# A change to a kernel

A Trainium2 kernel in raw Bass for eight cores. Each change is traced through the code before it is run; then its result is given, and at the end why.

## The inputs

From the reference program:

~~~python
kernel_name = 'mk_recurrent_d1_jaxref_1024_5ef590'
def setup_inputs(seed: int = 0):
    np.random.seed(seed)
    _w = jnp.asarray
    def _L0_attn_setup():
        import jax, jax.numpy as jnp
        import numpy as np
        B, L, D = (32, 2048, 1024)
        key = jax.random.key(seed)
        ks = jax.random.split(key, 6)
        x = jax.random.normal(ks[0], (B, L, D), dtype=jnp.float32)
        lam0 = jax.random.uniform(ks[1], (D,), minval=0.7, maxval=0.9, dtype=jnp.float32)
        lambda_log = jnp.log(lam0)
        gamma = jnp.ones((D,), dtype=jnp.float32)
        scale = 1.0 / np.sqrt(D)
        W_in = jax.random.normal(ks[2], (D, D), dtype=jnp.float32) * scale
        b_in = jnp.zeros((D,), dtype=jnp.float32)
        W_out = jax.random.normal(ks[3], (D, D), dtype=jnp.float32) * scale
        b_out = jnp.zeros((D,), dtype=jnp.float32)
        return {'x': x, 'lambda_log': lambda_log, 'gamma': gamma, 'W_in': W_in, 'b_in': b_in, 'W_out': W_out, 'b_out': b_out}
    _L0_attn_in = _L0_attn_setup()
    def _L0_ffn_setup():
        import jax, jax.numpy as jnp
        import numpy as np
        DIM = 1024
        HIDDEN = 3072
        SCALE = 1.0 / 127.0
        def _dequant(w_int, dtype):
            return w_int.astype(dtype) * jnp.asarray(SCALE, dtype)
        key = jax.random.key(seed)
        k_x, k_g, k_u, k_d = jax.random.split(key, 4)
        x = jax.random.normal(k_x, (4, 2048, DIM), dtype=jnp.float32)
        w_gate = jax.random.randint(k_g, (HIDDEN, DIM), -127, 128, dtype=jnp.int32)
        w_up = jax.random.randint(k_u, (HIDDEN, DIM), -127, 128, dtype=jnp.int32)
        w_down = jax.random.randint(k_d, (DIM, HIDDEN), -127, 128, dtype=jnp.int32)
        return {'x': x, 'w_gate': w_gate, 'w_up': w_up, 'w_down': w_down}
    _L0_ffn_in = _L0_ffn_setup()
    _d = {
        "L0_attn_x": _L0_attn_in["x"],
        "L0_attn_lambda_log": _L0_attn_in["lambda_log"],
        "L0_attn_gamma": _L0_attn_in["gamma"],
        "L0_attn_W_in": _L0_attn_in["W_in"],
        "L0_attn_b_in": _L0_attn_in["b_in"],
        "L0_attn_W_out": _L0_attn_in["W_out"],
        "L0_attn_b_out": _L0_attn_in["b_out"],
        "L0_ffn_w_gate": _L0_ffn_in["w_gate"],
        "L0_ffn_w_up": _L0_ffn_in["w_up"],
        "L0_ffn_w_down": _L0_ffn_in["w_down"],
    }
    _x0 = _d["L0_attn_x"]
    _d["L0_attn_x"] = jax.random.normal(jax.random.fold_in(jax.random.key(seed), 1), (2, 16384, 1024), dtype=_x0.dtype)
    del _x0
    return _d
~~~

## The kernel

This version passes the check below. Lines that stand in the diff are not repeated here, as marked.

~~~python
import contextlib
import numpy as np
import ml_dtypes
import concourse.bass as bass
import concourse.mybir as mybir
from concourse.bass_utils import run_bass_kernel_spmd
F32 = mybir.dt.float32
F16 = mybir.dt.float16
BF16 = mybir.dt.bfloat16
AF = mybir.ActivationFunctionType
ALU = mybir.AluOpType
D = 1024
H = 3072
T = 512
# ... lines 15 to 40 stand in the diff
    out_h = nc.dram_tensor("out", [NT * T, D], F32, kind="ExternalOutput").ap()
    ctx = contextlib.ExitStack()
# ... lines 43 to 61 stand in the diff
    sq6 = sb("sq6", [128, 6], F32)
    rstd6 = sb("rstd6", [128, 6], F32)
    negmr6 = sb("negmr6", [128, 6], F32)
    lam_sb = sb("lam_sb", [128, NK], F32)
    ll_sb = sb("ll_sb", [128, NK], F32)
    gam_sb = sb("gam_sb", [128, NK], F32)
    bin_sb = sb("bin_sb", [128, NK], F32)
    bgam_sb = sb("bgam_sb", [128, NK], F32)
    mask_sb = sb("mask_sb", [128, 1], F32)
    ident_sb = sb("ident_sb", [128, 128], F16)
    eps_sb = sb("eps_sb", [128, 1], F32)
    dummy_sb = sb("dummy_sb", [128, 1], F32)
    xw = xbuf[0]
    xnw = xbuf[0][:, 2 * D:3 * D].bitcast(F16)
    xnwT = s_sb[:, 0:NK * WARM].bitcast(F16)
    guw = s_sb[:, NK * WARM:2 * NK * WARM]
    pb = [ctx.enter_context(nc.psum_tensor(f"pb{i}", [128, 512], F32))
          for i in range(8)]
    pbh = [p[:, :].bitcast(F16) for p in pb]
    sem = lambda name: ctx.enter_context(nc.semaphore(name))
# ... lines 82 to 108 stand in the diff
    n_carry = lambda k: k + 1
    def width(k):
        return WARM if k == 0 else T
    def wait_x(eng, k):
        if k == 0:
            eng.wait_ge(s_xw, 16)
        elif k >= 2:
            eng.wait_ge(s_x[k % 2], 16 * (k // 2))
    def x_src(k):
        r0 = WARM + (k - 1) * T
        return xe[r0:r0 + T, :].rearrange("(j p) c -> p j c", p=128)
    def x_dst(k):
        return xbuf[k % 2][:, :].rearrange("p (j c) -> p j c", c=D)
    def tensor_prog(eng):
        def transpose_first():
            for j in range(4):
# ... lines 125 to 149 stand in the diff
                elif k == 1:
# ... lines 151 to 200 stand in the diff
                    eng.wait_ge(s_sev, n_s(k, b - 2))
                for kc in range(NK):
                    if b == 0:
                        eng.wait_ge(s_scan, n_u(k, kc))
                    ins = eng.matmul(
                        pb[b % 2][:, 0:512],
                        hTb[:, kc * T + m * 128:kc * T + m * 128 + 128],
                        woutT[:, kc * D + n * 512:kc * D + n * 512 + 512],
                        start=(kc == 0), stop=(kc == NK - 1))
                ins.then_inc(s_s, 1)
        def down(k, b):
            m, n = b // 2, b % 2
            if k >= 2:
                eng.wait_ge(s_dsilu, n_b(k - 1, b))
            if b < 2:
                eng.wait_ge(s_sev, n_s(k, 6 + b))
            for c in range(NHC):
# ... lines 218 to 242 stand in the diff
    def scalar_prog(eng):
        def sqrt(k, j, w):
            eng.wait_ge(s_aggr, n_stat(k, j))
            if k >= 2:
                eng.wait_ge(s_rstd, n_stat(k, j) - 1)
            a = 4 if k == 0 else j
            eng.activation(sq6[:, a:a + w], mv[:, 2 * a + 1:2 * (a + w):2], AF.Sqrt,
                           bias=eps_sb[:, 0:1]).then_inc(s_sqrt, 1)
        def ln_apply(k, j):
            eng.wait_ge(s_rstd, n_stat(k, j))
            if k == 1:
                eng.wait_ge(s_x1[j], 16)
            else:
                wait_x(eng, k)
            if k >= 2:
                eng.wait_ge(s_sev, n_s(k - 1, 2 * j + 1))
            a = 4 + j if k == 0 else j
            dst = xnw if k == 0 else xnb
            eng.activation(
                dst[:, j * D:(j + 1) * D], xbuf[k % 2][:, j * D:(j + 1) * D],
                AF.Identity, bias=negmr6[:, a:a + 1],
# ... lines 264 to 279 stand in the diff
            dst = guw if k == 0 else guT
# ... lines 281 to 316 stand in the diff
        eng.activation(dummy_sb[:, :], eps_sb[:, :], AF.Silu)
        tr_evict()
# ... lines 319 to 336 stand in the diff
                sqrt(k + 1, 0, 4)
                for j in range(4):
                    ln_apply(k + 1, j)
                    transpose(k + 1, j)
            eng.activation(dummy_sb[:, :], eps_sb[:, :], AF.Silu)
# ... lines 342 to 353 stand in the diff
            eng.drain()
            for i in range(w):
                ins = eng.bn_aggr(mv[:, 2 * (a + i):2 * (a + i) + 2],
                                  st[:, (j + i) * 12:(j + i + 1) * 12])
            ins.then_inc(s_aggr, 1)
        def rstd(k, j, w):
            a = 4 if k == 0 else j
            eng.wait_ge(s_sqrt, n_stat(k, j))
            eng.reciprocal(rstd6[:, a:a + w], sq6[:, a:a + w])
            eng.drain()
            eng.scalar_tensor_tensor(
                negmr6[:, a:a + w], mv[:, 2 * a:2 * (a + w):2], -1.0,
                rstd6[:, a:a + w], ALU.mult, ALU.mult).then_inc(s_rstd, 1)
# ... lines 367 to 373 stand in the diff
            eng.wait_ge(s_gu, n_u(k, ec))
            init = 0.0 if k == 0 else carry[:, ec:ec + 1]
            eng.tensor_tensor_scan(
                buf[:, ec * tw:(ec + 1) * tw],
                lam_sb[:, ec:ec + 1].broadcast_to([128, tw]),
                buf[:, ec * tw:(ec + 1) * tw],
                init, ALU.mult, ALU.add).then_inc(s_scan, 1)
        def save_carry(k):
            tw = width(k)
            buf = guw if k == 0 else guT[:, :]
            last = buf.rearrange("p (e t) -> p e t", t=tw)[:, :, tw - 1]
            eng.drain()
            if k == 0:
                eng.tensor_scalar_mul(carry[:, :], last, mask_sb[:, 0:1]).then_inc(s_carry, 1)
# ... lines 388 to 399 stand in the diff
            eng.wait_ge(s_r, n_r(k, m))
            eng.tensor_tensor(
                s_sb[:, m * D + n * 512:m * D + n * 512 + 512],
# ... lines 403 to 456 stand in the diff
                eng.drain()
                eng.tensor_add(xbuf[k % 2][:, blk], xbuf[k % 2][:, blk],
                               gslab[3][:, 256:512]).then_inc(s_comb_v, 1)
    def sync_prog(eng):
        for j in range(4):
# ... lines 462 to 473 stand in the diff
        eng.dma_start(out_h[rows, 0:512], xbuf[p][:, 3 * D:3 * D + 512]).then_inc(s_fin, 16)
        eng.wait_ge(s_comb, n_b(NT, 7))
        eng.wait_ge(s_comb_v, 1)
# ... lines 477 to 490 stand in the diff
            i = BORD.index(b)
            w = 256 if k == NT and b == 7 else 512
            blk = slice(m * D + n * 512, m * D + n * 512 + w)
            eng.wait_ge(s_dsilu, n_b(k, b))
            eng.tensor_mul(gslab[i % 4][:, 0:w], gslab[i % 4][:, 0:w], s_sb[:, blk])
            eng.drain()
            eng.tensor_add(xbuf[p][:, blk], xbuf[p][:, blk],
                           gslab[i % 4][:, 0:w]).then_inc(s_comb, 1)
            eng.drain()
        for j in range(4):
            eng.wait_ge(s_x1[j], 16)
# ... lines 502 to 527 stand in the diff
        eng.wait_ge(s_out[0], 64 * (NT // 2) - 16)
        eng.wait_ge(s_out[1], 64 * (NT // 2))
    with nc.Block() as block:
        @block.tensor
        def _(eng):
            tensor_prog(eng)
        @block.vector
        def _(eng):
            vector_prog(eng)
        @block.scalar
        def _(eng):
            scalar_prog(eng)
        @block.sync
        def _(eng):
            sync_prog(eng)
        @block.gpsimd
        def _(eng):
            gpsimd_prog(eng)
    ctx.close()
    return nc
def make_in_maps(inputs):
    x = np.ascontiguousarray(np.asarray(inputs["L0_attn_x"], dtype=np.float32))
    lam_log = np.asarray(inputs["L0_attn_lambda_log"], dtype=np.float32)
    gamma = np.asarray(inputs["L0_attn_gamma"], dtype=np.float32)
    w_in = np.asarray(inputs["L0_attn_W_in"], dtype=np.float32)
    b_in = np.asarray(inputs["L0_attn_b_in"], dtype=np.float32)
    w_out = np.asarray(inputs["L0_attn_W_out"], dtype=np.float32)
    b_out = np.asarray(inputs["L0_attn_b_out"], dtype=np.float32)
    wg = np.asarray(inputs["L0_ffn_w_gate"])
    wu = np.asarray(inputs["L0_ffn_w_up"])
    wd = np.asarray(inputs["L0_ffn_w_down"])
    def rows_of_partitions(w):
# ... lines 560 to 568 stand in the diff
        "wgu_t": np.ascontiguousarray(gu).astype(np.float16),
        "wd_t": rows_of_partitions(wd.T).astype(ml_dtypes.bfloat16),
        "ll": np.ascontiguousarray(lam_log.reshape(NK, 128).T),
        "gam": np.ascontiguousarray(gamma.reshape(NK, 128).T),
        "bin": np.ascontiguousarray(b_in.reshape(NK, 128).T),
        "bout": np.ascontiguousarray(b_out.reshape(1, D)),
        "ident": np.eye(128, dtype=np.float16),
        "epsv": np.full((128, 1), 1e-5, dtype=np.float32),
    }
    in_maps = []
    for core in range(8):
        b, q = core // 4, core % 4
        own = x[b, q * 4096:(q + 1) * 4096, :]
        if q > 0:
            warm = x[b, q * 4096 - WARM: q * 4096, :]
            mask = np.ones((128, 1), dtype=np.float32)
        else:
            warm = x[b, 0:WARM, :]
            mask = np.zeros((128, 1), dtype=np.float32)
        m = dict(shared)
        m["xe"] = np.ascontiguousarray(np.concatenate([warm, own], axis=0))
        m["mask"] = mask
        in_maps.append(m)
    return in_maps
def kernel(**inputs):
    nc = build_nc()
    in_maps = make_in_maps(inputs)
    res = run_bass_kernel_spmd(nc, in_maps, core_ids=list(range(8)))
    out = np.empty((2, 16384, D), dtype=np.float32)
    for core in range(8):
        b, q = core // 4, core % 4
        out[b, q * 4096:(q + 1) * 4096, :] = res.results[core]["out"]
    return out
~~~

## The check

Each version is built for the chip and then run in the instruction-level simulator with its race detector on. The run must end, and the outputs must be finite and agree with the reference within bounds. A version can fail by a data race, a semaphore race, a deadlock, NaN or inf, wrong values, a read of memory that it has not written, or a refusal by the build. The simulator fills memory that was never written with NaN and refuses most reads of bytes that still belong to an earlier tile.

## Change 1, to the kernel above

~~~diff
--- before.py
+++ after.py
@@ -15,26 +15,34 @@
 NT = 8
 NK = D // 128
 NHC = H // 128
-NGU = H // 256
+NG = H // 256
 WARM = 256
 QINV = 1.0 / 127.0
-NRING = 3
-NSETUP = 16 * 7
+NSETUP = 16 * 4
 BORD = (2, 3, 0, 1, 4, 5, 6, 7)
-C_WTR = 12
-C_WIN = 16
+G_WTR = 7
+G_WIN = 8
+A11, S2, S1, S3, A12, A22, S4 = range(7)
+A21 = S4
+SLOT = 2 * 4 * 128
+P1, P6, P5, P7, P2, P3, P4 = range(1, 8)
+G1, U1, G2, U2 = range(1, 5)
+D_U2, D_U4, D_C22, D_H11, D_C12, D_C21 = range(1, 7)
+A_P1, A_S11, A_S22, A_S12, A_S21 = range(1, 6)
+L_H22, L_H12, L_H21 = range(1, 4)
 def build_nc():
-    nc = bass.Bass("TRN2", target_bir_lowering=False)
+    nc = bass.Bass("TRN2", target_bir_lowering=False, dynamic_dma_scratch_size=2048)
     di = lambda name, sh, dt=F32: nc.dram_tensor(name, sh, dt, kind="ExternalInput").ap()
     xe = di("xe", [NT * T + WARM, D])
     win_t = di("win_t", [128, NK * D])
     wout_t = di("wout_t", [128, NK * D])
-    wgu_t = di("wgu_t", [NGU * 128, NK * 512], F16)
+    wgu_t = di("wgu_t", [NG * 128, 4 * SLOT], F16)
     wd_t = di("wd_t", [128, NHC * D], BF16)
     ll_h = di("ll", [128, NK])
     gam_h = di("gam", [128, NK])
     bin_h = di("bin", [128, NK])
     bout_h = di("bout", [1, D])
+    sums_h = nc.dram_tensor("sums", [NG * 128, 3 * SLOT], F16).ap()
     mask_h = di("mask", [128, 1])
     ident_h = di("ident", [128, 128], F16)
     eps_h = di("epsv", [128, 1])
@@ -43,19 +51,25 @@
     sb = lambda name, sh, dt: ctx.enter_context(nc.sbuf_tensor(name, sh, dt))
     winT = sb("winT", [128, NK * D], BF16)
     woutT = sb("woutT", [128, NK * D], BF16)
-    wgubuf = [sb(f"wgubuf{i}", [128, NK * 512], F16) for i in range(NRING)]
+    wbuf = [sb(f"wbuf{i}", [128, 7 * SLOT], F16) for i in range(2)]
     wdfull = sb("wdfull", [128, NHC * D], BF16)
     xbuf = [sb(f"xbuf{i}", [128, 4 * D], F32) for i in range(2)]
     xnb = sb("xnb", [128, 4 * D], F16)
     xnbT = sb("xnbT", [128, NK * T], F16)
+    tsum = sb("tsum", [128, 4 * 4 * 256], F16)
     guT = sb("guT", [128, NK * T], BF16)
     hTb = guT
     carry = sb("carry", [128, NK], F32)
     s_sb = sb("s_sb", [128, 4 * D], BF16)
     hbT = sb("hbT", [128, NHC * T], BF16)
-    siluT = [sb(f"siluT{i}", [128, T], BF16) for i in range(2)]
-    gslab = [sb(f"gslab{i}", [128, T], BF16) for i in range(4)]
-    boutb = sb("boutb", [128, D], F32)
+    silu = sb("silu", [128, 4 * 256], BF16)
+    pu = [sb(f"pu{i}", [128, 512], F32) for i in range(2)]
+    u4 = sb("u4", [128, 512], F32)
+    c22 = sb("c22", [128, 512], F32)
+    c12 = sb("c12", [128, 512], F32)
+    c21 = sb("c21", [128, 512], F32)
+    gslab = [c[:, :].bitcast(BF16)[:, i * 512:(i + 1) * 512] for c in (c22, c12) for i in range(2)]
+    boutb = sb("boutb", [128, D], BF16)
     stats = sb("stats", [128, 48], F32)
     statw = sb("statw", [128, 24], F32)
     mv = sb("mv", [128, 12], F32)
@@ -82,27 +96,42 @@
     s_x1 = [sem(f"s_x1_{j}") for j in range(4)]
     s_xw = sem("s_xw")
     s_x = [sem("s_x_even"), sem("s_x_odd")]
-    s_set, s_bout = sem("s_set"), sem("s_bout")
+    s_eps, s_id, s_set, s_bout = sem("s_eps"), sem("s_id"), sem("s_set"), sem("s_bout")
     s_win, s_wout = sem("s_win"), sem("s_wout")
     s_wd = [sem(f"s_wd{g}") for g in range(4)]
-    s_wgu = [sem(f"s_wgu{i}") for i in range(NRING)]
+    s_wa = [sem("s_wa_even"), sem("s_wa_odd")]
+    s_ws = [sem("s_ws_even"), sem("s_ws_odd")]
+    s_wb = [sem("s_wb_even"), sem("s_wb_odd")]
+    s_st = [sem("s_st_even"), sem("s_st_odd")]
+    s_p, s_d, s_a, s_l = sem("s_p"), sem("s_d"), sem("s_a"), sem("s_l")
+    s_sd, s_sp, s_s4, s_xt, s_t = sem("s_sd"), sem("s_sp"), sem("s_s4"), sem("s_xt"), sem("s_t")
     s_out = [sem("s_out_even"), sem("s_out_odd")]
     s_fin = sem("s_fin")
-    s_tr, s_u, s_gate, s_up = sem("s_tr"), sem("s_u"), sem("s_gate"), sem("s_up")
+    s_tr, s_u = sem("s_tr"), sem("s_u")
     s_s, s_down = sem("s_s"), sem("s_down")
     s_aggr, s_sqrt, s_rstd, s_ln = sem("s_aggr"), sem("s_sqrt"), sem("s_rstd"), sem("s_ln")
     s_lam, s_bgam, s_r = sem("s_lam"), sem("s_bgam"), sem("s_r")
-    s_xt = sem("s_xt")
     s_tev_a, s_tev_v = sem("s_tev_a"), sem("s_tev_v")
-    s_gu, s_gsilu, s_dsilu = sem("s_gu"), sem("s_gsilu"), sem("s_dsilu")
-    s_scan, s_carry, s_h, s_sev = sem("s_scan"), sem("s_carry"), sem("s_h"), sem("s_sev")
+    s_gu, s_dsilu = sem("s_gu"), sem("s_dsilu")
+    s_scan, s_carry, s_sev = sem("s_scan"), sem("s_carry"), sem("s_sev")
     s_comb, s_comb_v = sem("s_comb"), sem("s_comb_v")
     n_tr = lambda k, q: q + 1 if k == 1 else 5 + q
     n_tev = lambda k, i: i + 1 if k == 1 else 3
     n_ln = lambda k, j: j + 1 if k == 1 else 5 + j if k == 0 else 4 * k - 1 + j
     n_stat = lambda k, j: j + 1 if k == 1 else 5 if k == 0 else 4 + k
     n_u = lambda k, ec: 8 * k + ec + 1
-    n_c = lambda k, c: NHC * (k - 1) + c + 1
+    grp = lambda k, g: NG * (k - 1) + g
+    n_p = lambda G, i: 4 * G + i if G < NG else 4 * NG + 7 * (G - NG) + i
+    n_d = lambda G, i: 2 * G + i if G < NG else 2 * NG + 6 * (G - NG) + i
+    n_a = lambda G, i: 2 * G + i if G < NG else 2 * NG + 5 * (G - NG) + i
+    n_l = lambda G, i: 3 * (G - NG) + i
+    last_p = lambda G: n_p(G, U2 if G < NG else P4)
+    last_d = lambda G: n_d(G, 2 if G < NG else D_C21)
+    n_w = lambda G: 16 * (G // 2 + 1)
+    n_ws = lambda G: 16 * ((G - NG) // 2 + 1)
+    end = lambda k: grp(k, NG - 1)
+    def slot(G, i, n=1):
+        return wbuf[G % 2][:, i * SLOT:(i + n) * SLOT]
     n_s = lambda k, b: 8 * (k - 1) + b + 1
     n_r = lambda k, m: 4 * (k - 1) + m + 1
     n_b = lambda k, b: 8 * (k - 1) + BORD.index(b) + 1
@@ -125,25 +154,28 @@
                 eng.wait_ge(s_ln, n_ln(1, j))
                 for kc in range(NK):
                     ins = eng.transpose(
-                        pbh[kc // 2][:, (kc % 2) * T + j * 128:(kc % 2) * T + (j + 1) * 128],
+                        pbh[4 + kc // 2][:, (kc % 2) * T + j * 128:(kc % 2) * T + (j + 1) * 128],
                         xnb[:, j * D + kc * 128:j * D + (kc + 1) * 128],
                         ident_sb[:, :])
                     if j == 3 and kc % 2 == 1:
                         ins.then_inc(s_tr, 1)
         def transpose_warm():
             eng.wait_ge(s_ln, n_ln(0, 1))
+            eng.wait_ge(s_d, last_d(grp(1, G_WTR - 2)))
             for kc in range(NK):
                 for j in range(2):
                     ins = eng.transpose(
-                        pbh[kc // 4][:, (kc % 4) * WARM + j * 128:(kc % 4) * WARM + (j + 1) * 128],
+                        pbh[6 + kc // 4][:, (kc % 4) * WARM + j * 128:(kc % 4) * WARM + (j + 1) * 128],
                         xnw[:, j * D + kc * 128:j * D + (kc + 1) * 128],
                         ident_sb[:, :])
                 if kc % 4 == 3:
                     ins.then_inc(s_tr, 1)
         def project_in(k):
             tw = width(k)
+            b0 = 2 if k <= 1 else 4
             if k == 0:
                 eng.wait_ge(s_win, 16)
+                eng.wait_ge(s_d, last_d(grp(1, G_WIN - 2)))
             for ec in range(NK):
                 if ec >= 2:
                     eng.wait_ge(s_gu, n_u(k, ec - 2))
@@ -151,50 +183,88 @@
                     eng.wait_ge(s_gu, n_u(0, 6 + ec))
                 elif k >= 2:
                     eng.wait_ge(s_xt, 64 * (k - 1))
-                    eng.wait_ge(s_dsilu, n_b(k - 1, ec))
+                    eng.wait_ge(s_dsilu, n_b(k - 1, 4 + ec))
                 for kc in range(NK):
                     if ec == 0 and k == 0 and kc % 4 == 0:
                         eng.wait_ge(s_tev_v if kc else s_tev_a, n_tev(0, 0))
                     rhs = (xnwT[:, kc * WARM:(kc + 1) * WARM] if k == 0
                            else xnbT[:, kc * T:(kc + 1) * T])
                     ins = eng.matmul(
-                        pb[ec % 2][:, 0:tw],
+                        pb[b0 + ec % 2][:, 0:tw],
                         winT[:, kc * D + ec * 128:kc * D + ec * 128 + 128],
                         rhs, start=(kc == 0), stop=(kc == NK - 1))
                 ins.then_inc(s_u, 1)
-        def gate_up(k, c):
-            g, cc = c // 2, c % 2
-            G = (k - 1) * NGU + g
-            gb = 2 + 2 * cc
-            if cc == 0:
-                eng.wait_ge(s_wgu[G % NRING], 16 * (G // NRING + 1))
-            if c >= 2:
-                eng.wait_ge(s_gsilu, n_c(k, c - 2))
-            elif k >= 2:
-                eng.wait_ge(s_dsilu, n_b(k - 1, 3 if c == 0 else 5))
-            elif c == 0:
+        def plain_group(g):
+            G = grp(1, g)
+            bank = pb[4 * (G % 2):4 * (G % 2) + 4]
+            if g >= 2:
+                eng.wait_ge(s_d, last_d(G - 2))
+            elif g == 1:
                 eng.wait_ge(s_tev_a, n_tev(1, 1))
                 eng.wait_ge(s_tev_v, n_tev(1, 1))
-            for kc in range(NK):
-                ins = eng.matmul(
-                    pb[gb][:, 0:512],
-                    wgubuf[G % NRING][:, kc * 512 + cc * 128:kc * 512 + cc * 128 + 128],
-                    xnbT[:, kc * T:(kc + 1) * T],
-                    start=(kc == 0), stop=(kc == NK - 1))
-            ins.then_inc(s_gate, 1)
-            if c >= 2:
-                eng.wait_ge(s_h, n_c(k, c - 2))
-            for kc in range(NK):
-                ins = eng.matmul(
-                    pb[gb + 1][:, 0:512],
-                    wgubuf[G % NRING][:, kc * 512 + 256 + cc * 128:kc * 512 + 256 + cc * 128 + 128],
-                    xnbT[:, kc * T:(kc + 1) * T],
-                    start=(kc == 0), stop=(kc == NK - 1))
-            ins.then_inc(s_up, 1)
+            if g == G_WTR:
+                eng.wait_ge(s_tev_a, n_tev(0, 0))
+                eng.wait_ge(s_tev_v, n_tev(0, 0))
+            eng.wait_ge(s_wa[G % 2], n_w(G))
+            eng.wait_ge(s_wb[G % 2], n_w(G))
+            for i, (lo, hi, half) in enumerate(((A11, A12, 0), (A11, A12, 1),
+                                                (A21, A22, 0), (A21, A22, 1))):
+                if g == G_WIN and i == 2:
+                    eng.wait_ge(s_gu, n_u(1, 7))
+                for kc in range(NK):
+                    if g == 0 and i == 0 and kc % 2 == 0:
+                        eng.wait_ge(s_tev_v if kc % 4 else s_tev_a, n_tev(1, kc // 4))
+                    w = slot(G, hi if kc >= 4 else lo)
+                    col = half * 512 + (kc % 4) * 128
+                    ins = eng.matmul(
+                        bank[i][:, :], w[:, col:col + 128],
+                        xnbT[:, kc * T:(kc + 1) * T],
+                        start=(kc == 0), stop=(kc == NK - 1))
+                ins.then_inc(s_p, 1)
+        def group(k, g):
+            G = grp(k, g)
+            q = G % 2
+            pa, pp6, pp5, pp7 = pb[4 * q:4 * q + 4]
+            b11 = lambda kc: xnbT[:, kc * T:kc * T + 256]
+            b21 = lambda kc: xnbT[:, (4 + kc) * T:(4 + kc) * T + 256]
+            b22 = lambda kc: xnbT[:, (4 + kc) * T + 256:(5 + kc) * T]
+            tt = lambda i: lambda kc: tsum[:, (i * 4 + kc) * 256:(i * 4 + kc + 1) * 256]
+            def product(bank, piece, rhs, first):
+                w = slot(G, piece)
+                for half in range(2):
+                    for kc in range(4):
+                        ins = eng.matmul(
+                            bank[:, half * 256:half * 256 + 256],
+                            w[:, half * 512 + kc * 128:half * 512 + kc * 128 + 128],
+                            rhs(kc), start=(first and half == 0 and kc == 0),
+                            stop=(half == 1 and kc == 3), skip_group_check=True)
+                ins.then_inc(s_p, 1)
+            if g >= 2:
+                eng.wait_ge(s_d, last_d(G - 2))
+            elif g == 0:
+                eng.wait_ge(s_dsilu, n_b(k - 1, 1))
+                eng.wait_ge(s_t, k - 1)
+            else:
+                eng.wait_ge(s_dsilu, n_b(k - 1, 7))
+                eng.wait_ge(s_gu, n_u(k, 7))
+            eng.wait_ge(s_wa[q], n_w(G))
+            product(pa, A11, b11, True)
+            eng.wait_ge(s_ws[q], n_ws(G))
+            product(pp6, S2, tt(1), True)
+            product(pp5, S1, tt(0), True)
+            product(pp7, S3, tt(2), True)
+            eng.wait_ge(s_wb[q], n_w(G))
+            eng.wait_ge(s_a, n_a(G, A_P1))
+            product(pa, A12, b21, False)
+            eng.wait_ge(s_s4, G - NG + 1)
+            eng.wait_ge(s_d, n_d(G, D_U4))
+            product(pp5, S4, b22, False)
+            eng.wait_ge(s_d, n_d(G, D_C22))
+            product(pp7, A22, tt(3), False)
         def project_out(k):
             if k == 1:
                 eng.wait_ge(s_wout, 16)
-            eng.wait_ge(s_gu, n_u(k, 7))
+            eng.wait_ge(s_d, last_d(end(k) - 1))
             for b in range(8):
                 m, n = b // 2, b % 2
                 if b >= 2:
@@ -218,25 +288,30 @@
                 if k == 1 and c % 6 == 0 and b == BORD[0]:
                     eng.wait_ge(s_wd[c // 6], 16)
                 if b == BORD[0] and c == 0:
-                    eng.wait_ge(s_h, n_c(k, NHC - 1))
+                    eng.wait_ge(s_d, last_d(end(k)))
+                    if k >= 2:
+                        eng.wait_ge(s_l, n_l(end(k), L_H21))
                 ins = eng.matmul(
                     pb[b][:, 0:512],
                     hbT[:, c * T + m * 128:c * T + m * 128 + 128],
                     wdfull[:, c * D + n * 512:c * D + n * 512 + 512],
                     start=(c == 0), stop=(c == NHC - 1))
             ins.then_inc(s_down, 1)
-        eng.wait_ge(s_set, NSETUP)
+        eng.wait_ge(s_id, 16)
         transpose_first()
         for k in range(1, NT + 1):
             if k >= 2:
                 project_in(k)
-            for c in range(NHC):
-                if k == 1 and c == C_WTR:
+            for g in range(NG):
+                if k >= 2:
+                    group(k, g)
+                    continue
+                if g == G_WTR:
                     transpose_warm()
-                if k == 1 and c == C_WIN:
+                if g == G_WIN:
                     project_in(0)
                     project_in(1)
-                gate_up(k, c)
+                plain_group(g)
             project_out(k)
             for b in BORD:
                 down(k, b)
@@ -264,16 +339,17 @@
                 scale=rstd6[:, a:a + 1]).then_inc(s_ln, 1)
         def transpose(k, j):
             eng.wait_ge(s_ln, n_ln(k, j))
-            eng.wait_ge(s_up, n_c(k - 1, NHC - 1))
+            eng.wait_ge(s_p, last_p(end(k - 1)))
             eng.dma_start_transpose(
                 xnbT[:, :].rearrange("p (k t) -> p k t", t=T)[:, :, j * 128:(j + 1) * 128],
                 xnb[:, j * D:(j + 1) * D]).then_inc(s_xt, 16)
         def tr_evict():
             for q in (0, 2):
                 eng.wait_ge(s_tr, n_tr(1, q))
-                eng.copy(xnbT[:, q * D:(q + 1) * D], pbh[q][:, :]).then_inc(s_tev_a, 1)
+                eng.copy(xnbT[:, q * D:(q + 1) * D], pbh[q + 4][:, :]).then_inc(s_tev_a, 1)
         def gu(k):
             tw = width(k)
+            b0 = 2 if k <= 1 else 4
             if k >= 2:
                 eng.wait_ge(s_carry, n_carry(k - 1))
                 eng.wait_ge(s_s, n_s(k - 1, 7))
@@ -281,36 +357,63 @@
             for ec in range(NK):
                 eng.wait_ge(s_u, n_u(k, ec))
                 eng.activation(
-                    dst[:, ec * tw:(ec + 1) * tw], pb[ec % 2][:, 0:tw],
+                    dst[:, ec * tw:(ec + 1) * tw], pb[b0 + ec % 2][:, 0:tw],
                     AF.Identity, bias=bgam_sb[:, ec:ec + 1],
                     scale=gam_sb[:, ec:ec + 1]).then_inc(s_gu, 1)
-        def gate_silu(k, c):
-            eng.wait_ge(s_gate, n_c(k, c))
-            if c >= 2:
-                eng.wait_ge(s_h, n_c(k, c - 2))
-            eng.activation(
-                siluT[c % 2][:, :], pb[2 + 2 * (c % 2)][:, 0:512],
-                AF.Silu, scale=QINV).then_inc(s_gsilu, 1)
+        def plain_group(g):
+            G = grp(1, g)
+            for i in range(2):
+                eng.wait_ge(s_p, n_p(G, G2 if i else G1))
+                if g >= 1:
+                    eng.wait_ge(s_d, n_d(G - 1, i + 1))
+                eng.activation(silu[:, i * 512:(i + 1) * 512], pb[4 * (G % 2) + 2 * i][:, :],
+                               AF.Silu, scale=QINV).then_inc(s_a, 1)
+        def group(k, g):
+            G = grp(k, g)
+            pa = pb[4 * (G % 2)]
+            def gate(col, src):
+                eng.activation(silu[:, col:col + 256], src[:, 0:256],
+                               AF.Silu, scale=QINV).then_inc(s_a, 1)
+            eng.wait_ge(s_p, n_p(G, P1))
+            if G >= NG + 2:
+                eng.wait_ge(s_d, n_d(G - 2, D_C21))
+            eng.copy(pu[G % 2][:, :], pa[:, :]).then_inc(s_a, 1)
+            eng.wait_ge(s_p, n_p(G, P2))
+            eng.wait_ge(s_d, last_d(G - 1))
+            gate(0, pa)
+            eng.wait_ge(s_d, n_d(G, D_C22))
+            if G > NG:
+                eng.wait_ge(s_l, n_l(G - 1, L_H22))
+            gate(768, c22)
+            eng.wait_ge(s_d, n_d(G, D_C12))
+            if G > NG:
+                eng.wait_ge(s_l, n_l(G - 1, L_H12))
+            gate(256, c12)
+            eng.wait_ge(s_d, n_d(G, D_C21))
+            if G > NG:
+                eng.wait_ge(s_l, n_l(G - 1, L_H21))
+            gate(512, c21)
         def down_silu(k, b):
             i = BORD.index(b)
             eng.wait_ge(s_down, n_b(k, b))
-            if k >= 2 or i >= 4:
+            if i >= 4:
                 eng.wait_ge(s_comb, n_b(k, b) - 4)
+            elif k >= 2:
+                eng.wait_ge(s_l, n_l(end(k), L_H21))
             if k == NT and b == 7:
                 for h in range(2):
                     eng.activation(gslab[i % 4][:, h * 256:(h + 1) * 256],
                                    pb[b][:, h * 256:(h + 1) * 256], AF.Silu,
-                                   scale=QINV).then_inc(s_dsilu, 1)
+                                   scale=QINV * QINV).then_inc(s_dsilu, 1)
                 return
             eng.activation(gslab[i % 4][:, :], pb[b][:, 0:512], AF.Silu,
-                           scale=QINV).then_inc(s_dsilu, 1)
-        for src, dst in ((eps_h, eps_sb), (ident_h, ident_sb), (ll_h, ll_sb),
-                         (gam_h, gam_sb), (bin_h, bin_sb), (mask_h, mask_sb),
-                         ):
+                           scale=QINV * QINV).then_inc(s_dsilu, 1)
+        eng.dma_start(eps_sb[:, :], eps_h[:, :]).then_inc(s_eps, 16)
+        eng.dma_start(ident_sb[:, :], ident_h[:, :]).then_inc(s_id, 16)
+        for src, dst in ((ll_h, ll_sb), (gam_h, gam_sb), (bin_h, bin_sb), (mask_h, mask_sb)):
             eng.dma_start(dst[:, :], src[:, :]).then_inc(s_set, 16)
-        eng.dma_start(boutb[:, :], bout_h[0:1, :].to_broadcast([128, D])).then_inc(s_set, 16)
-        eng.wait_ge(s_set, NSETUP)
-        eng.activation(lam_sb[:, :], ll_sb[:, :], AF.Exp).then_inc(s_lam, 1)
+        eng.wait_ge(s_eps, 16)
+        eng.activation(dummy_sb[:, :], eps_sb[:, :], AF.Sqrt)
         for j in range(4):
             sqrt(1, j, 1)
             ln_apply(1, j)
@@ -319,18 +422,24 @@
         for k in range(1, NT + 1):
             if k >= 2:
                 gu(k)
-            for c in range(NHC):
-                if k == 1 and c == C_WTR:
+            for g in range(NG):
+                if k >= 2:
+                    group(k, g)
+                    continue
+                if g == G_WTR:
                     eng.wait_ge(s_tr, n_tr(0, 0))
-                    eng.copy(xnwT[:, 0:D], pbh[0][:, :]).then_inc(s_tev_a, 1)
-                if k == 1 and c == C_WIN:
+                    eng.copy(xnwT[:, 0:D], pbh[6][:, :]).then_inc(s_tev_a, 1)
+                if g == G_WIN:
                     eng.wait_ge(s_bgam, 1)
                     gu(0)
                     gu(1)
-                gate_silu(k, c)
-                if k == 1 and c == 6:
+                plain_group(g)
+                if g == 3:
                     sqrt(0, 0, 2)
-                if k == 1 and c == 8:
+                    eng.wait_ge(s_set, NSETUP)
+                    eng.activation(lam_sb[:, :], ll_sb[:, :], AF.Exp).then_inc(s_lam, 1)
+                    eng.activation(dummy_sb[:, :], eps_sb[:, :], AF.Silu)
+                if g == 4:
                     ln_apply(0, 0)
                     ln_apply(0, 1)
             if k < NT:
@@ -342,12 +451,12 @@
             for b in BORD:
                 down_silu(k, b)
     def vector_prog(eng):
+        def bn_half(k, i):
+            st = statw if k == 0 else stats
+            eng.bn_stats(st[:, i * 6:i * 6 + 6], xbuf[k % 2][:, i * 512:i * 512 + 512])
         def bn(k, j):
-            st = statw if k == 0 else stats
-            for h in range(2):
-                eng.bn_stats(
-                    st[:, j * 12 + 6 * h:j * 12 + 6 * h + 6],
-                    xbuf[k % 2][:, j * D + 512 * h:j * D + 512 * h + 512])
+            bn_half(k, 2 * j)
+            bn_half(k, 2 * j + 1)
         def aggr(k, j, w):
             st = statw if k == 0 else stats
             a = 4 if k == 0 else j
@@ -367,7 +476,7 @@
         def tr_evict():
             for q in (1, 3):
                 eng.wait_ge(s_tr, n_tr(1, q))
-                eng.tensor_copy(xnbT[:, q * D:(q + 1) * D], pbh[q][:, :]).then_inc(s_tev_v, 1)
+                eng.tensor_copy(xnbT[:, q * D:(q + 1) * D], pbh[q + 4][:, :]).then_inc(s_tev_v, 1)
         def scan(k, ec):
             tw = width(k)
             buf = guw if k == 0 else guT
@@ -388,12 +497,64 @@
             else:
                 eng.tensor_copy(carry[:, :], last).then_inc(s_carry, 1)
             eng.drain()
-        def hidden(k, c):
-            eng.wait_ge(s_up, n_c(k, c))
-            eng.wait_ge(s_gsilu, n_c(k, c))
-            eng.scalar_tensor_tensor(
-                hbT[:, c * T:(c + 1) * T], pb[3 + 2 * (c % 2)][:, 0:512],
-                QINV, siluT[c % 2][:, :], ALU.mult, ALU.mult).then_inc(s_h, 1)
+        def weight_sums(g):
+            G = grp(1, g)
+            if g >= 2:
+                eng.wait_ge(s_st[G % 2], 16 * (g // 2))
+            eng.wait_ge(s_wa[G % 2], n_w(G))
+            eng.wait_ge(s_wb[G % 2], n_w(G))
+            eng.tensor_add(slot(G, S1), slot(G, A21), slot(G, A22))
+            eng.drain()
+            eng.tensor_sub(slot(G, S2), slot(G, S1), slot(G, A11)).then_inc(s_sd, 1)
+        def token_sums(k):
+            x4 = xnbT[:, :].rearrange("p (d k h t) -> p d k h t", d=2, h=2, t=256)
+            t4 = tsum[:, :].rearrange("p (i k t) -> p i k t", i=4, t=256)
+            eng.wait_ge(s_xt, 64 * (k - 1))
+            eng.wait_ge(s_p, last_p(end(k - 1)))
+            eng.tensor_sub(t4[:, 0], x4[:, 0, :, 1], x4[:, 0, :, 0])
+            eng.tensor_sub(t4[:, 2], x4[:, 1, :, 1], x4[:, 0, :, 1])
+            eng.drain()
+            eng.tensor_sub(t4[:, 1], x4[:, 1, :, 1], t4[:, 0])
+            eng.drain()
+            eng.tensor_sub(t4[:, 3], x4[:, 1, :, 0], t4[:, 1]).then_inc(s_t, 1)
+        def plain_group(g):
+            G = grp(1, g)
+            for i in range(2):
+                c = 2 * g + i
+                eng.wait_ge(s_p, n_p(G, U2 if i else U1))
+                eng.wait_ge(s_a, n_a(G, i + 1))
+                eng.tensor_mul(hbT[:, c * T:(c + 1) * T], pb[4 * (G % 2) + 2 * i + 1][:, :],
+                               silu[:, i * 512:(i + 1) * 512]).then_inc(s_d, 1)
+        def group(k, g):
+            G = grp(k, g)
+            pa, pp6, pp5, pp7 = pb[4 * (G % 2):4 * (G % 2) + 4]
+            u2 = pu[G % 2]
+            h1 = 2 * g * T
+            eng.wait_ge(s_a, n_a(G, A_P1))
+            eng.wait_ge(s_p, n_p(G, P6))
+            eng.tensor_add(u2[:, :], pp6[:, :], u2[:, :]).then_inc(s_d, 1)
+            eng.drain()
+            eng.wait_ge(s_p, n_p(G, P5))
+            eng.tensor_add(u4[:, :], pp5[:, :], u2[:, :]).then_inc(s_d, 1)
+            eng.drain()
+            eng.wait_ge(s_p, n_p(G, P7))
+            if g == 0:
+                eng.wait_ge(s_comb, n_b(k - 1, 7))
+            else:
+                eng.wait_ge(s_l, n_l(G - 1, L_H22))
+            eng.tensor_add(c22[:, :], pp7[:, :], u4[:, :]).then_inc(s_d, 1)
+            eng.wait_ge(s_a, n_a(G, A_S11))
+            if g == 0:
+                eng.wait_ge(s_down, n_b(k - 1, 7))
+            eng.tensor_mul(hbT[:, h1:h1 + 256], pa[:, 256:512], silu[:, 0:256]).then_inc(s_d, 1)
+            eng.wait_ge(s_p, n_p(G, P3))
+            if g >= 1:
+                eng.wait_ge(s_l, n_l(G - 1, L_H12))
+            eng.tensor_add(c12[:, :], pp5[:, :], u2[:, :]).then_inc(s_d, 1)
+            eng.wait_ge(s_p, n_p(G, P4))
+            if g >= 1:
+                eng.wait_ge(s_l, n_l(G - 1, L_H21))
+            eng.tensor_add(c21[:, :], pp7[:, :], u2[:, :]).then_inc(s_d, 1)
         def s_evict(k, b):
             m, n = b // 2, b % 2
             eng.wait_ge(s_s, n_s(k, b))
@@ -403,54 +564,61 @@
                 pb[b % 2][:, 0:512],
                 xnb[:, m * D + n * 512:m * D + n * 512 + 512],
                 ALU.add).then_inc(s_sev, 1)
-        eng.wait_ge(s_set, NSETUP)
-        eng.tensor_mul(bgam_sb[:, :], bin_sb[:, :], gam_sb[:, :]).then_inc(s_bgam, 1)
         for j in range(4):
             eng.wait_ge(s_x1[j], 16)
             bn(1, j)
             aggr(1, j, 1)
-            rstd(1, j, 1)
+            if j:
+                rstd(1, j - 1, 1)
+        rstd(1, 3, 1)
         tr_evict()
         for k in range(1, NT + 1):
-            for c in range(NHC):
-                if k == 1 and c == C_WTR:
+            if k >= 2:
+                for ec in range(NK):
+                    scan(k, ec)
+                save_carry(k)
+            for g in range(NG):
+                if k >= 2:
+                    group(k, g)
+                    continue
+                if g == G_WTR:
                     eng.wait_ge(s_tr, n_tr(0, 1))
-                    eng.tensor_copy(xnwT[:, D:2 * D], pbh[1][:, :]).then_inc(s_tev_v, 1)
-                if k == 1 and c == C_WIN:
+                    eng.tensor_copy(xnwT[:, D:2 * D], pbh[7][:, :]).then_inc(s_tev_v, 1)
+                if g == G_WIN:
                     eng.wait_ge(s_lam, 1)
                     for ec in range(NK):
                         scan(0, ec)
                     save_carry(0)
-                if k >= 2 and c == 0:
-                    eng.wait_ge(s_down, n_b(k - 1, 7))
-                hidden(k, c)
-                if k == 1 and c == 5:
+                weight_sums(g)
+                plain_group(g)
+                if g == 2:
                     wait_x(eng, 0)
                     bn(0, 0)
                     bn(0, 1)
                     aggr(0, 0, 2)
-                if k == 1 and c == 7:
+                if g == 3:
                     rstd(0, 0, 2)
-                if k == 1 and c >= C_WIN:
-                    scan(1, c - C_WIN)
-                elif k >= 2 and c % 3 == 1:
-                    scan(k, c // 3)
-                if k < NT and 17 <= c < 21:
-                    if c == 17:
-                        wait_x(eng, k + 1)
-                    bn(k + 1, c - 17)
-                if k < NT and c == 22:
-                    aggr(k + 1, 0, 4)
-            save_carry(k)
-            if k >= 2:
+                    eng.wait_ge(s_set, NSETUP)
+                    eng.tensor_mul(bgam_sb[:, :], bin_sb[:, :], gam_sb[:, :]).then_inc(s_bgam, 1)
+                if g >= G_WIN:
+                    scan(1, 2 * (g - G_WIN))
+                    scan(1, 2 * (g - G_WIN) + 1)
+            if k == 1:
+                save_carry(1)
+                eng.wait_ge(s_u, n_u(0, 7))
+            else:
                 eng.wait_ge(s_comb, n_b(k - 1, 7))
+            if k < NT:
+                wait_x(eng, k + 1)
+            for b in range(8):
+                s_evict(k, b)
+                if k < NT:
+                    bn_half(k + 1, b)
+            if k < NT:
+                aggr(k + 1, 0, 4)
+                rstd(k + 1, 0, 4)
+                token_sums(k + 1)
             else:
-                eng.wait_ge(s_u, n_u(0, 7))
-            for b in range(8):
-                if b == 2 and k < NT:
-                    rstd(k + 1, 0, 4)
-                s_evict(k, b)
-            if k == NT:
                 eng.wait_ge(s_dsilu, n_b(k, 7) + 1)
                 blk = slice(3 * D + 768, 3 * D + 1024)
                 eng.tensor_mul(gslab[3][:, 256:512], gslab[3][:, 256:512], s_sb[:, blk])
@@ -462,12 +630,32 @@
             r0 = WARM + j * 128
             eng.dma_start(xbuf[1][:, j * D:(j + 1) * D],
                           xe[r0:r0 + 128, :]).then_inc(s_x1[j], 16)
-        for G in range(NT * NGU):
-            if G >= NRING:
-                eng.wait_ge(s_up, 2 * (G - NRING) + 2)
-            g = G % NGU
-            eng.dma_start(wgubuf[G % NRING][:, :],
-                          wgu_t[g * 128:(g + 1) * 128, :]).then_inc(s_wgu[G % NRING], 16)
+        for G in range(NT * NG):
+            g, q = G % NG, G % 2
+            rows = slice(g * 128, (g + 1) * 128)
+            if G >= 2:
+                eng.wait_ge(s_p, n_p(G - 2, U1 if G - 2 < NG else P1))
+            eng.dma_start(slot(G, A11), wgu_t[rows, 0:SLOT]).then_inc(s_wa[q], 16)
+            if G >= NG:
+                eng.wait_ge(s_st[q], 16 * (NG // 2))
+                if G - 2 >= NG:
+                    eng.wait_ge(s_p, n_p(G - 2, P7))
+                eng.dma_start(slot(G, S2, 3), sums_h[rows, :]).then_inc(s_ws[q], 16)
+            if G >= 2:
+                eng.wait_ge(s_p, last_p(G - 2))
+            if G < NG:
+                if G >= 2:
+                    eng.wait_ge(s_sd, G - 1)
+                    eng.wait_ge(s_sp, G - 1)
+                eng.dma_start(slot(G, A12, 3), wgu_t[rows, SLOT:4 * SLOT]).then_inc(s_wb[q], 16)
+            else:
+                eng.dma_start(slot(G, A12, 2), wgu_t[rows, SLOT:3 * SLOT]).then_inc(s_wb[q], 16)
+            if 1 <= G <= NG:
+                g1 = G - 1
+                eng.wait_ge(s_sd, g1 + 1)
+                eng.wait_ge(s_sp, g1 + 1)
+                eng.dma_start(sums_h[g1 * 128:(g1 + 1) * 128, :],
+                              slot(g1, S2, 3)).then_inc(s_st[g1 % 2], 16)
         p = NT % 2
         rows = slice((NT - 1) * T + 384, NT * T)
         eng.wait_ge(s_comb, n_b(NT, 6))
@@ -477,14 +665,40 @@
         eng.dma_start(out_h[rows, 512:1024], xbuf[p][:, 3 * D + 512:4 * D]).then_inc(s_fin, 16)
         eng.wait_ge(s_fin, 32)
     def gpsimd_prog(eng):
-        def residual(k):
-            for m in range(4):
-                if m == 0 and k == 1:
-                    eng.wait_ge(s_tr, n_tr(1, 3))
-                elif m == 0:
-                    eng.wait_ge(s_xt, 64 * (k - 1))
-                blk = slice(m * D, (m + 1) * D)
-                eng.tensor_add(xnb[:, blk], xnb[:, blk], boutb[:, :]).then_inc(s_r, 1)
+        def residual(k, m):
+            if k == 1:
+                eng.wait_ge(s_tr, n_tr(1, 3))
+            else:
+                eng.wait_ge(s_xt, 64 * (k - 1))
+            blk = slice(m * D, (m + 1) * D)
+            eng.tensor_add(xnb[:, blk], xnb[:, blk], boutb[:, :]).then_inc(s_r, 1)
+        def weight_diff(g):
+            G = grp(1, g)
+            if g >= 2:
+                eng.wait_ge(s_st[G % 2], 16 * (g // 2))
+            eng.wait_ge(s_wa[G % 2], n_w(G))
+            eng.wait_ge(s_wb[G % 2], n_w(G))
+            eng.tensor_sub(slot(G, S3), slot(G, A11), slot(G, A21)).then_inc(s_sp, 1)
+        def fourth_sum(G):
+            eng.wait_ge(s_ws[G % 2], n_ws(G))
+            eng.wait_ge(s_wb[G % 2], n_w(G))
+            eng.tensor_sub(slot(G, S4), slot(G, A12), slot(G, S2)).then_inc(s_s4, 1)
+        def hidden(k, g):
+            G = grp(k, g)
+            h1, h2 = 2 * g * T, (2 * g + 1) * T
+            eng.wait_ge(s_a, n_a(G, A_S22))
+            if g == 0:
+                eng.wait_ge(s_down, n_b(k - 1, 7))
+            eng.tensor_mul(hbT[:, h2 + 256:h2 + 512], c22[:, 256:512],
+                           silu[:, 768:1024]).then_inc(s_l, 1)
+            if g + 1 < NG:
+                fourth_sum(G + 1)
+            eng.wait_ge(s_a, n_a(G, A_S12))
+            eng.tensor_mul(hbT[:, h1 + 256:h1 + 512], c12[:, 256:512],
+                           silu[:, 256:512]).then_inc(s_l, 1)
+            eng.wait_ge(s_a, n_a(G, A_S21))
+            eng.tensor_mul(hbT[:, h2:h2 + 256], c21[:, 256:512],
+                           silu[:, 512:768]).then_inc(s_l, 1)
         def combine(k, b):
             p = k % 2
             m, n = b // 2, b % 2
@@ -502,26 +716,37 @@
         eng.dma_start(xw[:, 0:2 * D].rearrange("p (j c) -> p j c", c=D),
                       xe[0:WARM, :].rearrange("(j p) c -> p j c", p=128)).then_inc(s_xw, 16)
         eng.dma_start(winT[:, :], win_t[:, :]).then_inc(s_win, 16)
-        eng.wait_ge(s_set, NSETUP)
-        residual(1)
-        eng.wait_ge(s_tr, n_tr(0, 1))
-        eng.dma_start(x_dst(2), x_src(2)).then_inc(s_x[0], 16)
-        eng.dma_start(woutT[:, :], wout_t[:, :]).then_inc(s_wout, 16)
-        for g in range(4):
-            eng.wait_ge(s_up, n_c(1, C_WIN + g))
-            eng.dma_start(wdfull[:, g * 6 * D:(g + 1) * 6 * D],
-                          wd_t[:, g * 6 * D:(g + 1) * 6 * D]).then_inc(s_wd[g], 16)
+        eng.dma_start(boutb[:, :], bout_h[0:1, :].to_broadcast([128, D])).then_inc(s_bout, 16)
+        weight_diff(0)
+        eng.wait_ge(s_bout, 16)
+        for g in range(1, NG):
+            weight_diff(g)
+            if g <= 4:
+                residual(1, g - 1)
+            if g == G_WTR:
+                eng.wait_ge(s_tr, n_tr(0, 1))
+                eng.dma_start(x_dst(2), x_src(2)).then_inc(s_x[0], 16)
+                eng.dma_start(woutT[:, :], wout_t[:, :]).then_inc(s_wout, 16)
+            if g >= G_WIN:
+                i = g - G_WIN
+                eng.dma_start(wdfull[:, i * 6 * D:(i + 1) * 6 * D],
+                              wd_t[:, i * 6 * D:(i + 1) * 6 * D]).then_inc(s_wd[i], 16)
         for k in range(1, NT + 1):
             p = k % 2
             if k >= 2:
-                residual(k)
-            for b in BORD:
+                for g in range(NG):
+                    hidden(k, g)
+            for i, b in enumerate(BORD):
                 m, n = b // 2, b % 2
                 combine(k, b)
                 if n == 1 and not (k == NT and m == 3):
                     eng.dma_start(
                         out_h[(k - 1) * T + m * 128:(k - 1) * T + m * 128 + 128, :],
                         xbuf[p][:, m * D:(m + 1) * D]).then_inc(s_out[p], 16)
+                if k < NT and 3 <= i < 7:
+                    residual(k + 1, i - 3)
+            if k < NT:
+                fourth_sum(grp(k + 1, 0))
             if k + 2 <= NT:
                 eng.wait_ge(s_out[p], 64 * ((k + 1) // 2))
                 eng.dma_start(x_dst(k + 2), x_src(k + 2)).then_inc(s_x[p], 16)
@@ -560,9 +785,10 @@
         n = w.shape[0] // 128
         return np.ascontiguousarray(
             w.reshape(n, 128, w.shape[1]).transpose(1, 0, 2).reshape(128, -1))
-    gu = np.concatenate([wg.T.reshape(NK, 128, NGU, 256),
-                         wu.T.reshape(NK, 128, NGU, 256)], axis=3)
-    gu = gu.transpose(2, 1, 0, 3).reshape(NGU * 128, NK * 512)
+    gu = np.stack([wg, wu]).reshape(2, NG, 2, 128, 2, 4, 128)
+    gu = gu.transpose(1, 6, 2, 4, 0, 5, 3)
+    gu = np.stack([gu[:, :, 0, 0], gu[:, :, 0, 1], gu[:, :, 1, 1], gu[:, :, 1, 0]], axis=2)
+    gu = gu.reshape(NG * 128, 4 * SLOT)
     shared = {
         "win_t": rows_of_partitions(w_in.T),
         "wout_t": rows_of_partitions(w_out.T),
~~~

### Trace

1. Hunks in order.
- Constants: `NGU` becomes `NG` = 12; slot indices `A11..S4` (`A21 = S4`); counters for products, evictions, activations and Pool multiplies.
- DMA scratch set to 2048; `wgu_t` re-laid; new DRAM `sums`.
- SBUF: two `wbuf` of 7 slots replace three weight buffers; `tsum`, `silu`, `pu`, `u4`, `c22`, `c12`, `c21` are new; `gslab` is now views of `c22`/`c12`; `boutb` is BF16.
- Semaphores: `s_wa`, `s_ws`, `s_wb`, `s_st` per parity; `s_p`, `s_d`, `s_a`, `s_l`, `s_sd`, `s_sp`, `s_s4`, `s_t`.
- Tensor: first transposes move to banks 4-7, warm ones to 6-7, projection to 2/3 or 4/5; `plain_group` for k=1, seven-product `group` for k>=2.
- Scalar: activations per group, `QINV * QINV` at down.
- Vector: weight sums, token sums, evictions; scans move ahead of the groups.
- Sync: weight loads, loads of sums, stores of sums.
- Pool: `weight_diff`, `fourth_sum`, `hidden`, residual interleaved with combine.
- Host: `gu` re-laid.

2. Does SBUF still fit? Bytes per partition: `winT` 16384 and `woutT` 16384 give 32768; `wbuf` 2 x 14336 gives 61440; `wdfull` 49152 gives 110592; `xbuf` 32768 gives 143360; `xnb`, `xnbT`, `tsum`, `guT`, `s_sb` at 8192 each give 184320; `hbT` 24576 gives 208896; `silu` 2048, `pu` 4096, `u4` 2048, the three c tiles 6144, `boutb` 2048 give 225280. The small tiles add roughly 0.9 KiB, about 226200. The Trainium skill's SBUF page gives 224 KiB active, 229376; less the 2048 scratch is 227328. It fits by about 1.1 KiB, unless padding of the small tiles is large.

3. Is the algebra right? The slots hold S1 = A21+A22, S2 = S1-A11, S3 = A11-A21, S4 = A12-S2. `token_sums` gives T1 = B12-B11, T3 = B22-B12, T2 = B22-T1 and t4[3] = B21-T2. `u2` = P1+P6, `u4` = u2+P5, c22 = u4+P7, pp5 later holds P5+P3 so c12 = u2+P5+P3, and pp7 holds P7+A22(B21-T2), so c21 follows. These are the Winograd identities. The host axes go to (g, p, row, col, gate/up, kc, r), and the stack order A11, A12, A22, A21 lands in slots 0, 4, 5, 6. Integer sums reach at most 508, exact in F16. The lost `QINV` on the up factor returns as `QINV * QINV` at down. The values are sound.

4. Are the PSUM flags right? In `product`, only half 0, kc 0 of a first product starts. That clears the bank's bits, so half 1's first matmul overwrites. A second product with `first=False` adds onto set bits, and it follows the reads: `s_a` for P1's copy, `D_U4` for pp5, `D_C22` for pp7. This closes.

5. Do the counts agree? `s_p` gains 4 per plain group and 7 per later one, in the order P1, P6, P5, P7, P2, P3, P4 of the constants. `s_d` gains 2 then 6, `s_a` 2 then 5 (gates 0, 768, 256, 512 match S11, S22, S12, S21), `s_l` 3. `n_p(12, 7)` = 55 is what the tensor stream has issued by then.

6. Is A11 of a plain group overwritten while the sums still read it? For G=2 the load waits `n_p(0, U1)` = 2. The preceding iteration, G=1, ends with `eng.wait_ge(s_sd, g1 + 1)` and the same on `s_sp`, for g1=0. Vector and Pool are done with slot 0 before iteration 2 starts. G=7 and G=12 repeat this with g1=5 and g1=10. Closed.

7. Are S1..S3 overwritten by a next plain group before their store completes? `weight_sums(2)` waits `s_st[0]` >= 16, `weight_sums(10)` >= 80: the full counts for g-2. The reload at G=12 waits 96, reached by the store of g1=10 in iteration 11; G=13 needs g1=11, stored in iteration 12. Closed.

8. Who reads S2 in the later groups? The tensor engine in P6, and Pool: `eng.tensor_sub(slot(G, S4), slot(G, A12), slot(G, S2)).then_inc(s_s4, 1)`. Who overwrites it? Sync at G+2 with `eng.dma_start(slot(G, S2, 3), sums_h[rows, :])`, behind `eng.wait_ge(s_p, n_p(G - 2, P7))`. Does P7 imply that the Pool read is over?

9. Trace G=16, rewriting `wbuf[0]` slots 1-3 while group 14 is current. In `group` for 14, the lines ahead of P7 wait only `s_d` for `last_d(12)`, `s_wa` and `s_ws`. The wait `eng.wait_ge(s_s4, G - NG + 1)` stands after P7 and after P2. So P7 of 14 carries no word of `fourth_sum(14)`.

10. Is there an indirect order? Pool runs `fourth_sum(14)` inside `hidden` of group 13, after its multiply waiting `n_a(13, A_S22)`. Group 13's P4 waits `n_d(13, D_C22)`, and the scalar gate S22 only follows that eviction. Vector's c22 of 13 waited `n_l(12, L_H22)`, which covers at most `fourth_sum(12)`; P3 of 13 covers `fourth_sum(13)`. The scalar copy of P1 for 13 follows gates of 12, which reach Pool work of 11. Sync in iteration 15 waited `last_p(13)`: the same horizon. `s_st` counts are old stores. Nothing reaches `fourth_sum(14)`.

11. First instance: G=14 against `fourth_sum(12)`, issued by Pool after all k=1 combines. Scalar's later down activations wait `s_comb` only up to the count before last four, and P7 of 12 waits `s_dsilu`, `s_t` and the weights. No link is found there either. By contrast A12's reload waits `last_p(G - 2)`, which includes P3 behind `s_s4`, so A12 and S4 are safe; S2 alone is left uncovered.

12. Remaining places. `gslab` over `c22`/`c12`: the first c22 write of a block waits `s_comb` at `n_b(k - 1, 7)`, and c12 follows in Vector order. Hidden's Pool operands are all SBUF, so no PSUM access there. Warm transposes on banks 6-7 wait `last_d(5)`; `plain_group(7)` waits their evictions. `project_in(0)` on banks 2-3 waits `last_d(6)`, and group 8 holds its banks 2-3 until `s_gu` reaches `n_u(1, 7)`. Sqrt and rstd of the warm rows at g=3 follow the aggregate at g=2, so no cycle shows.

13. Weighing: values, counts and space hold up. The uncovered write is the load of S2 at G >= 14 against Pool's read in `fourth_sum(G - 2)`. In time Pool may well finish first, since the four products and DMA latency intervene, but no wait orders the pair, and a race detector working on order should report it. The forecast is a data race on `wbuf`; a pass would need a detector that only sees overlap in time.

Verdict before the run: it fails with a data race (chance of passing: 17 in 100).

### Result

The version failed with a data race.

~~~text
RaceCondition: Single-core race (core 0)
WRITE(wbuf0) without proper synchronization with prior op READ(wbuf0) which is Pool instruction #54, but this WRITE is only synchronized with Pool instructions through #38. The current op is SDMA packets on HWDGE queue of SP (qSPDynamicHW) engines 0,1,2,3,4,5,6,7,8,9,10,11,12,13,14,15 (#47 on engine 0).
Prior Instruction I-13874 :  PL TensorTensor out=[dt.float16@wbuf0_set+6144:[[7168, 128], [1, 1024]]] in=[dt.float16@wbuf0_set+4096:[[7168, 128], [1, 1024]], dt.float16@wbuf0_set+1024:[[7168, 128], [1, 1024]]] op=AluOpType.subtract  update:S[s_s4]++1
Current Instruction I-13173 :  SP DMACopy out=[dt.float16@wbuf0_set+1024:[[7168, 128], [1, 3072]]] in=[dt.float16@sums_set+786432:[[3072, 128], [1, 3072]]] queue=qSPDynamicHW mode=Copy oob_is_err=True cce_op=AluOpType.bypass single_packet=False ant_dge_precooked=True  update:S[s_ws_even]+=16
~~~

## Trying a fix

Steps 8 to 11 found it. Source offset 786432 is 2 x 128 x 3072, so SP loads the sums of G=14 over `wbuf0` slots 1-3; Pool #54 is `fourth_sum(12)`, reading S2 at +1024. The load must also wait for that `s_s4` count, G - NG - 1.

~~~diff
--- before.py
+++ after.py
@@ -641,4 +641,5 @@
                 if G - 2 >= NG:
                     eng.wait_ge(s_p, n_p(G - 2, P7))
+                    eng.wait_ge(s_s4, G - NG - 1)
                 eng.dma_start(slot(G, S2, 3), sums_h[rows, :]).then_inc(s_ws[q], 16)
             if G >= 2:
~~~

At G=14 the wait asks for 1, the increment of `fourth_sum(12)`, and each later G asks for one more. Pool's read then precedes every reload of S2. No deadlock is added: the A12 load of the same iteration already waits `last_p(G - 2)`, behind the same `s_s4` count, and `fourth_sum(G - 2)` needs only earlier loads. The remaining risk is another fault in code that the stopped run never reached. Chance of passing: 83 in 100.

The patched version passed the check.

The pass confirms that the missing order was the fault; the patched version was not run on a chip. The added wait cures it and weakens no check. What it gives up is a possible overlap: the load of S2, S1 and S3 can no longer start between P7 and Pool's subtract, though Pool reads S2 alone of the three. The printed lines show no other place that needs the same wait.

## Why change 1 failed

The DMA that rewrites a buffer must be ordered after every read of the old contents. Before the change only the tensor engine read the weight buffers, and the wait on `s_up` covered it. The Trainium skill's architecture overview says engines run in parallel and meet only through semaphores, so a chip could build S4 from another group's S2 and give wrong values, depending on timing (not run).

The trace in hindsight. The forecast was right, and by the true cause. Step 9 decided it, and step 11 took it to the first instance. The offset in `sums` gives only g = 2, which G=26 shares; Pool's #54 is too early for `fourth_sum(24)`, which follows more than 80 Pool instructions.

Step 10 has one loose phrase: "follows gates of 12, which reach Pool work of 11". The gates wait on `s_l` only under `if G > NG`, so the gates of group 12 wait on no `s_l`, and `hidden` runs only for k >= 2, so it never serves group 11. Those gates reach Pool through Vector's c22 of group 12, which waits `s_comb` for all k=1 combines; `weight_diff(11)` lies before these, and `fourth_sum(14)` far after. The conclusion stands.

The failing run settles step 13's doubt whether the detector reports a missing order. The patched version's pass supports steps 2 to 7 in the simulator only.

To carry over. When a buffer reloaded by DMA gains a second reader on another engine, check that the wait before the reload covers each reader, directly or through other waits. A semaphore of one reader proves the other's read only if its counted increment is itself ordered after that read.
